# A change to a kernel

A Trainium2 kernel in raw Bass. Each change is traced through the code before it is run; then its result is given, and at the end why.

## The inputs

From the reference program:

~~~python
kernel_name = 'mk_adj_ffn_d1_adj_r2_10da6a'
_drawn_inputs = setup_inputs
def setup_inputs(seed: int=0):
    np.random.seed(seed)
    _w = jnp.asarray
    def _rec_inputs():
        import jax
        import jax.numpy as jnp
        _gk = jax.random.key(seed)
        x = -0.0002928 + 1 * jax.random.normal(jax.random.fold_in(_gk, 1), (128, 64, 128), jnp.float32)
        _a = jax.random.bernoulli(jax.random.fold_in(_gk, 2), 0.125, (64, 64))
        _a = jnp.logical_or(_a, jnp.swapaxes(_a, -1, -2))
        _a = jnp.logical_or(_a, jnp.eye(64, dtype=bool))
        adj = _a.astype(jnp.int32)
        return (x, adj)
    x, adj = _rec_inputs()
    def _L0_gnn_setup():
        import jax, jax.numpy as jnp
        import numpy as np
        ALPHA = 0.2
        key = jax.random.key(seed)
        k1, k2, k3, k4 = jax.random.split(key, 4)
        B, N, Din, Dout = (8, 1024, 128, 128)
        h = jax.random.normal(k1, (B, N, Din), dtype=jnp.float32)
        adj = jax.random.randint(k2, (N, N), 0, 2, dtype=jnp.int32)
        w_bound = float(np.sqrt(6.0 / (Din + Dout)))
        a_bound = float(np.sqrt(6.0 / (2 * Dout + 1)))
        W = jax.random.uniform(k3, (Din, Dout), dtype=jnp.float32, minval=-w_bound, maxval=w_bound)
        a = jax.random.uniform(k4, (2 * Dout, 1), dtype=jnp.float32, minval=-a_bound, maxval=a_bound)
        return {'h': h, 'adj': adj, 'W': W, 'a': a}
    _L0_gnn_all = _L0_gnn_setup()
    _L0_gnn_in = {k: v for k, v in _L0_gnn_all.items() if k in ('W', 'a')}
    del _L0_gnn_all
    def _L0_ffn_setup():
        import jax, jax.numpy as jnp
        import numpy as np
        B, S, D, H, E, K = (8, 4096, 128, 512, 8, 2)
        key = jax.random.key(seed)
        ks = jax.random.split(key, 7)
        s_in = 1.0 / np.sqrt(D)
        s_hid = 1.0 / np.sqrt(H)
        return {'x': jax.random.normal(ks[0], (B, S, D), dtype=jnp.float32), 'Wg': jax.random.uniform(ks[1], (E, D), jnp.float32, -s_in, s_in), 'bg': jax.random.uniform(ks[2], (E,), jnp.float32, -s_in, s_in), 'W1': jax.random.uniform(ks[3], (E, H, D), jnp.float32, -s_in, s_in), 'b1': jax.random.uniform(ks[4], (E, H), jnp.float32, -s_in, s_in), 'W2': jax.random.uniform(ks[5], (E, D, H), jnp.float32, -s_hid, s_hid), 'b2': jax.random.uniform(ks[6], (E, D), jnp.float32, -s_hid, s_hid)}
    _L0_ffn_all = _L0_ffn_setup()
    _L0_ffn_in = {k: v for k, v in _L0_ffn_all.items() if k in ('Wg', 'bg', 'W1', 'b1', 'W2', 'b2')}
    del _L0_ffn_all
    return {'x': x, 'adj': adj, 'L0_gnn_W': _L0_gnn_in['W'], 'L0_gnn_a': _L0_gnn_in['a'], 'L0_ffn_Wg': _L0_ffn_in['Wg'], 'L0_ffn_bg': _L0_ffn_in['bg'], 'L0_ffn_W1': _L0_ffn_in['W1'], 'L0_ffn_b1': _L0_ffn_in['b1'], 'L0_ffn_W2': _L0_ffn_in['W2'], 'L0_ffn_b2': _L0_ffn_in['b2']}
def setup_inputs(seed=0):
    import zlib
    import numpy as np
    out = dict(_drawn_inputs(seed))
    spreads = {}
    factors = {'L0_ffn_b1': 4.006, 'L0_ffn_b2': 3.186}
    for name, (base, spread) in spreads.items():
        noise = np.random.default_rng([zlib.crc32(name.encode()), seed]).standard_normal(out[name].shape)
        drawn = base * np.exp(spread * noise) if base else spread * noise
        out[name] = jnp.asarray(drawn.astype(out[name].dtype))
    for name, factor in factors.items():
        out[name] = (out[name] * factor).astype(out[name].dtype)
    return out
~~~

## The kernel

This version passes the check below. Parts that the changes do not touch are left out, as marked.

~~~python
import concourse.bass as bass
from concourse import mybir
from contextlib import ExitStack
F32 = mybir.dt.float32
F32R = mybir.dt.float32r
BF16 = mybir.dt.bfloat16
I32 = mybir.dt.int32
U32 = mybir.dt.uint32
ALU = mybir.AluOpType
ACT = mybir.ActivationFunctionType
AX = mybir.AxisListType.X
P = 128
NODES = 64
TOKENS = 128 * NODES
D = 128
H = 512
E = 8
SUB = 4
GROUP = SUB * P
GROUPS = TOKENS // GROUP
# ... lines 21 to 23 left out
CAP = TOKENS + GROUP
EPS = 1e-5
SLOPE = 0.2
AHEAD = 4
BATCHES = [slice(0, 1), slice(1, AHEAD)]
BATCH = AHEAD - 1
FULL = TOKENS // GROUP
BUFS = 4
QUADS = 7
POOL_SUMS = 4
PE_SUMS = 7
PE_FIRST = 4
WARM_START, WARM_FIRST = 10, 8
FILL_STEP, FILL_NORM = 3, 8
SURE = 4
SURE_BLOCKS = 2 * SURE
# ... lines 40 to 45 stand in the diff
LEAD = 2
FIRST = 1
HIGH, LOW = 14, 15
C_IDENT = 0
C_BEFORE = C_IDENT + P
C_EXPERT = C_BEFORE + P
C_BASE = C_EXPERT + 2 * SUB * E
C_TOKEN = C_BASE + SUB * E
C_PAD = C_TOKEN + 2 * SUB
C_FULL = C_PAD + SUB
C_END = C_FULL + FULL
def shape_constants(np):
    c = np.zeros((P, C_END), np.float32)
    c[:, C_IDENT:C_IDENT + P] = np.eye(P)
    c[:, C_BEFORE:C_BEFORE + P] = np.triu(np.ones((P, P)), 1)
    c[:, C_EXPERT:C_BASE] = np.tile(np.arange(E), 2 * SUB)
# ... lines 62 to 68 left out
def gnn_moe_kernel(nc, x, adj, w, wt, a, wg_t, bg, w1_t, b1_t, w2_t, b2_t, consts, out):
    ctx = ExitStack()
    with ctx:
# ... lines 72 to 81 left out
        ident = cst[:, C_IDENT:C_IDENT + P]
        expert_no = cst[:, C_EXPERT:C_BASE].rearrange("p (k s e) -> p k s e", k=2, s=SUB)
        ident_b = sb("ident_b", [P, P], BF16)
# ... lines 85 to 91 left out
        w_sb = sb("w_sb", [P, D])
# ... lines 93 to 95 left out
        w_a = sb("w_a", [P, 2, P])
        adj_i = sb("adj_i", [P, P], I32)
        mask_b = sb("mask_b", [P, SUB, P], BF16)
# ... lines 99 to 109 left out
        x_all = sb("x_all", [P, GROUPS, SUB, D])
        bn1 = sb("bn1", [P, BATCH, SUB, 6])
        mv1 = sb("mv1", [P, AHEAD, SUB, 2])
        var1 = sb("var1", [P, AHEAD, SUB])
        rstd1 = sb("rstd1", [P, AHEAD, SUB])
        bn3 = sb("bn3", [P, SUB, 6])
# ... lines 116 to 125 left out
        xn1 = sb("xn1", [P, SUB, D])
        xn1_t = sb("xn1_t", [P, GROUP])
        z = sb("z", [P, SUB, P])
        wh = sb("wh", [P, SUB, D])
        score = sb("score", [P, SUB, P])
        neg_max = sb("neg_max", [P, SUB])
        prob = sb("prob", [P, SUB, P])
        psum_row = sb("psum_row", [P, SUB])
        prob_t = sb("prob_t", [P, SUB, P])
        inv_sum = sb("inv_sum", [P, SUB])
# ... lines 136 to 152 left out
        rank = sb("rank", [P, SUB, E])
# ... lines 154 to 184 left out
        bank = [ctx.enter_context(nc.psum_tensor(f"bank{n}", [P, 512], F32)) for n in range(8)]
        ps_t1, ps_z, ps_wh, ps_tp, ps_av, ps_t3, ps_route, ps_setup = bank
        ps_gate, ps_rank, ps_count = ps_route[:, 0:SUB * E], ps_setup[:, 0:SUB * E], ps_setup[:, 64:64 + E]
# ... lines 188 to 190 left out
        c_w = sem("c_w")
# ... lines 192 to 208 left out
        wa_ok = sem("wa_ok")
        mask_ok = sem("mask_ok")
# ... lines 211 to 220 left out
        rstd1_ok = sem("rstd1_ok")
# ... lines 222 to 229 left out
        xn1_ok = sem("xn1_ok")
        xn1_ps = sem("xn1_ps")
        xn1_t_ok = sem("xn1_t_ok")
        z_ps = sem("z_ps")
        wh_ps = sem("wh_ps")
        z_ok = sem("z_ok")
        wh_ok = sem("wh_ok")
        score_ok = sem("score_ok")
        neg_ok = sem("neg_ok")
        exp_ok = sem("exp_ok")
# ... lines 240 to 242 left out
        inv_ok = sem("inv_ok")
        hrelu_ok = sem("hrelu_ok")
        hexp_ok = sem("hexp_ok")
# ... lines 246 to 249 left out
        xn2_t_ok = sem("xn2_t_ok")
# ... lines 251 to 305 left out
        x_in = [sem(f"x_in{n}") for n in range(LOADS)]
        rows_out = [sem(f"rows_out{q}") for q in range(2)]
        scattered = [sem(f"scattered{b}") for b in range(BUFS)]
        def tiles(ap):
            return ap[:, :].rearrange("p (t j) -> p t j", t=SUB)
        def later(n):
            return not isinstance(n, int) or n > 0
# ... lines 313 to 342 left out
        def _(sp):
            sp.dma_start(a_sb[:, :], a).then_inc(c_a, 16)
            sp.dma_start(cst[:, :], consts).then_inc(c_cst, 16)
            sp.dma_start(x_all[:, 0, :, :], x_groups[0]).then_inc(x_in[0], 16)
# ... lines 347 to 350 left out
            sp.dma_start(w_sb[:, :], w).then_inc(c_w, 16)
            sp.dma_start(x_all[:, 1, :, :], x_groups[1]).then_inc(x_in[1], 16)
            sp.dma_start(wg_sb[:, :], wg_t).then_inc(c_wg, 16)
            sp.dma_start(bg_sb[:, :], bg.partition_broadcast(P)).then_inc(c_bg, 16)
            for g in range(2, LOADS):
                sp.dma_start(x_all[:, g, :, :], x_groups[g]).then_inc(x_in[g], 16)
            with sp.Fori(1, GROUPS // LOADS) as m:
                for n in range(LOADS):
                    sp.wait_ge(x_in[n], 16 * m)
                    sp.dma_start(x_all[:, bass.ds(LOADS * m + n, 1), :, :],
                                 x_groups[bass.ds(LOADS * m + n, 1)].rearrange("g p s d -> p g s d")).then_inc(x_in[n], 16)
# ... lines 362 to 418 left out
        def _(pool):
# ... lines 420 to 426 left out
            for n in range(LOADS):
                pool.wait_ge(x_in[n], 16 * (GROUPS // LOADS))
# ... lines 429 to 432 left out
            def step(t, groups, q, m):
                gr = groups[4]
                if gr is not None:
# ... lines 436 to 445 left out
            def send_rows(i, b, landings=()):
                pool.wait_ge(ys_ok, i + (FIRST + 2))
                pool.sem_inc(stood, 1)
                for t in range(SUB):
                    if t == SUB // 2 and landings:
                        for of, sent in landings:
                            pool.wait_ge(scattered[of], sent * (16 * SUB))
# ... lines 453 to 456 left out
            def pool_sum(g):
                pool.wait_ge(moe_got[g], 16)
                x2 = x_all[:, g, :, :].rearrange("p s d -> p (s d)")
# ... lines 460 to 481 left out
        def _(act):
            nc.scalar.preload_act_table_set("natural_log_exp_and_others")
            act.wait_ge(c_cst, 16)
            nc.scalar.copy(act_scratch[:, :], cst[:, 0:1]).then_inc(yb_ok, FIRST)
            def high_halves(e):
                act.wait_ge(c_w1, 16)
                act.wait_ge(c_w2, 16)
                nc.scalar.copy(w1_hi[:, bass.ds(e, 1), :].rearrange("p e h -> p (e h)"),
                               w1_raw[:, bass.ds(e, 1), :].rearrange("p e h -> p (e h)"))
                nc.scalar.copy(w2_hi[:, bass.ds(e, 1), :, :].rearrange("p e c d -> p (e c d)"),
                               w2_raw[:, bass.ds(e, 1), :, :].rearrange("p e c d -> p (e c d)")).then_inc(hi_ok, 1)
            act.wait_ge(wa_ps, 1)
            nc.scalar.copy(w_a[:, :, :], ps_setup[:, 0:2 * P].rearrange("p (k j) -> p k j", k=2)).then_inc(wa_ok, 1)
            def first_root(b):
                n = BATCHES[b].stop - BATCHES[b].start
                act.wait_ge(var1_ok, b + 1)
                if b > 0:
                    act.wait_ge(rstd1_ok, b)
# ... lines 500 to 502 left out
            def gap_exp(gl):
                act.wait_ge(gap_ok, gl + 1)
                nc.scalar.activation(gap_e[:, :], gap[:, :], ACT.Exp).then_inc(gape_ok, 1)
            def softmax_exp(g1):
                act.wait_ge(neg_ok, g1 + 1)
                if later(g1):
                    act.wait_ge(prob_ps, g1)
                for j in range(SUB):
                    nc.scalar.activation(prob[:, j, :], score[:, j, :], ACT.Exp, bias=neg_max[:, j:j + 1],
                                         accum_out=psum_row[:, j:j + 1]).then_inc(exp_ok, 1)
            def turned_prob(g1):
                act.wait_ge(prob_ps, g1 + 1)
                if later(g1):
                    act.wait_ge(av_ps, g1)
                nc.scalar.copy(prob_t[:, :, :], tiles(ps_tp)).then_inc(prob_t_ok, 1)
            def second_root(gx):
                act.wait_ge(var2_ok, gx + 1)
                n = norms(gx)
                nc.scalar.activation(log2_v[:, 0:n, :], var2[:, 0:n, :], ACT.Ln).then_inc(log2_ok, 1)
                act.wait_ge(log2_ok, gx + 1)
                nc.scalar.activation(root2[:, 0:n, :], log2_v[:, 0:n, :], ACT.Exp, scale=-0.5).then_inc(root2_ok, 1)
            def elu_relu(g1):
                act.wait_ge(av_ps, g1 + 1)
                act.wait_ge(inv_ok, g1 + 1)
                if later(g1):
                    act.wait_ge(u_ok, g1)
                for j in range(SUB):
                    last = nc.scalar.activation(hrelu[:, j, :], tiles(ps_av)[:, j, :], ACT.Relu, scale=inv_sum[:, j:j + 1])
                last.then_inc(hrelu_ok, 1)
            def elu_exp(g1):
                for j in range(SUB):
                    last = nc.scalar.activation(hexp[:, j, :], tiles(ps_av)[:, j, :], ACT.Exp, scale=inv_sum[:, j:j + 1])
                last.then_inc(hexp_ok, 1)
            def second_norm(gx, q):
                act.wait_ge(shift_ok, gx + 1)
                if later(gx - 1):
                    act.wait_ge(rowx_ok, 32 * (gx - 1))
                for j in range(SUB):
                    nc.scalar.activation(xn2[q][:, j, :], x_all[:, bass.ds(gx, 1), j, :].rearrange("p g d -> p (g d)"), ACT.Identity, bias=shift[:, j:j + 1],
                                         scale=rstds[:, bass.ds(gx, 1), 0, j]).then_inc(xn2_ok, 1)
            def turned_norm(gx):
                act.wait_ge(xn2_ps, gx + 1)
# ... lines 545 to 552 stand in the diff
                    softmax_exp(g1)
                if isinstance(t, int) and 0 <= t - HIGH < 2:
                    high_halves(t - HIGH)
                if g1 is not None:
                    turned_prob(g1)
                if gx is not None:
                    second_root(gx)
                if g0 is not None:
                    act.wait_ge(xn1_ps, g0 + 1)
                    if later(g0):
                        act.wait_ge(wh_ps, g0)
                    nc.scalar.copy(xn1_t[:, :], ps_t1[:, :]).then_inc(xn1_t_ok, 1)
                if gl is not None:
                    gap_exp(gl)
                if g1 is not None:
                    elu_relu(g1)
                    elu_exp(g1)
                if g0 is not None:
                    act.wait_ge(z_ps, g0 + 1)
                    if later(g0):
                        act.wait_ge(score_ok, g0)
                    nc.scalar.copy(z[:, :, :], tiles(ps_z)).then_inc(z_ok, 1)
                if gx is not None:
                    second_norm(gx, q)
                if g0 is not None:
                    act.wait_ge(wh_ps, g0 + 1)
                    nc.scalar.copy(wh[:, :, :], tiles(ps_wh)).then_inc(wh_ok, 1)
                if gx is not None:
                    turned_norm(gx)
                if isinstance(t, int) and t + 1 < len(BATCHES):
                    first_root(t + 1)
            def round_x(i):
                act.wait_ge(xs_ps, i + FIRST + 1)
                nc.scalar.copy(xh[:, :], ps_x[:, :]).then_inc(xh_ok, 1)
# ... lines 587 to 597 left out
            def drain():
                last = GROUPS - 1
                softmax_exp(last)
                turned_prob(last)
                second_root(last - 1)
                gap_exp(last - 2)
                elu_relu(last)
                round_x(0)
                elu_exp(last)
                second_norm(last - 1, 0)
# ... lines 608 to 613 left out
                turned_norm(last - 1)
                hidden(0, 0, 1)
                second_root(last)
                hidden(0, 0, 2)
                gap_exp(last - 1)
# ... lines 619 to 621 left out
                second_norm(last, 1)
                turned_norm(last)
# ... lines 624 to 626 left out
                gap_exp(last)
# ... lines 628 to 667 left out
            for g in range(GROUPS):
                act.wait_ge(final_ok, g + 1)
                act.dma_start(out_groups[g], x_all[:, g, :, :]).then_inc(out_ok, 16)
            act.wait_ge(out_ok, 16 * GROUPS)
        @block.vector
        def _(dve):
# ... lines 674 to 697 left out
            last.then_inc(mask_ok, 1)
            def first_stats(b):
                for g in range(BATCHES[b].start, BATCHES[b].stop):
                    dve.wait_ge(x_in[g % LOADS], 16 * (g // LOADS + 1))
# ... lines 702 to 710 left out
                nc.vector.tensor_scalar(var1[:, BATCHES[b], :], mv1[:, BATCHES[b], :, 1], EPS, None, ALU.add).then_inc(var1_ok, 1)
            def first_rstd(b):
                n = BATCHES[b].stop - BATCHES[b].start
                dve.wait_ge(root1_ok, b + 1)
                nc.vector.tensor_tensor(square[:, 0:n, :], root[:, 0:n, :], root[:, 0:n, :], ALU.mult).then_inc(square1_ok, 1)
# ... lines 716 to 719 left out
                nc.vector.scalar_tensor_tensor(rstd1[:, BATCHES[b], :], square[:, 0:n, :], 1.5, root[:, 0:n, :], ALU.add, ALU.mult
                                               ).then_inc(rstd1_ok, 1)
# ... lines 722 to 734 left out
            def add_bases(gr):
                dve.wait_ge(rank_ok, gr + 1)
                nc.vector.tensor_tensor(slot_p[:, :, :, :], chosen[:, :, :, :],
                                        rank[:, None, :, :].to_broadcast([P, 2, SUB, E]), ALU.mult
# ... lines 739 to 743 left out
            def write_slots(gr, q, m):
                dve.wait_ge(slotp_ok, gr + 1)
                if later(m - 2):
                    dve.wait_ge(rows_out[q], 16 * 2 * SUB * (m - 2))
                with nc.allow_low_precision(reason="one term of a sum is a slot's number, the others are zero"):
                    nc.vector.tensor_reduce(slot_i[q][:, :], slot_p[:, :, :, :].rearrange("p k t e -> p (k t) e"),
                                            AX, ALU.add).then_inc(slot_ok, 1)
            def elu_sum(gx):
                dve.wait_ge(hrelu_ok, gx + 1)
                dve.wait_ge(hexp_ok, gx + 1)
                nc.vector.scalar_tensor_tensor(u[:, :, :], hrelu[:, :, :], 1.0, hexp[:, :, :], ALU.add, ALU.min
                                               ).then_inc(u_ok, 1)
            def residual(gx):
                dve.wait_ge(u_ok, gx + 1)
                nc.vector.scalar_tensor_tensor(x_all[:, bass.ds(gx, 1), :, :].rearrange("p g s d -> p (g s) d"),
                                               u[:, :, :], -1.0,
                                               x_all[:, bass.ds(gx, 1), :, :].rearrange("p g s d -> p (g s) d"),
                                               ALU.add, ALU.add).then_inc(x2_ok, 1)
            def second_stats(gx):
                dve.wait_ge(x2_ok, gx + 1)
                dve.sem_inc(met, 1)
                for j in range(SUB):
                    last = nc.vector.bn_stats(bn2[:, j, :], x_all[:, bass.ds(gx, 1), j, :].rearrange("p g d -> p (g d)"))
                last.then_inc(stats2_ok, 1)
            def next_tokens(gl):
                if later(gl):
                    dve.wait_ge(rowid_ok, gl)
                    dve.wait_ge(token_ok, gl)
                nc.vector.tensor_scalar(token_f[:, :, :], token_f[:, :, :], float(GROUP), None, ALU.add).then_inc(token_ok, 1)
            def second_var(gx):
                dve.wait_ge(stats2_ok, gx + 1)
                dve.sem_inc(met, 1)
                for j in range(SUB):
                    last = nc.vector.bn_aggr(mv2[:, j, :], bn2[:, j, :])
                if norms(gx) > 1:
                    for j in range(SUB):
                        last = nc.vector.bn_aggr(mv3[:, j, :], bn3[:, j, :])
                last.then_inc(aggr2_ok, 1)
                dve.wait_ge(aggr2_ok, gx + 1)
                last = nc.vector.tensor_scalar(var2[:, 0, :], mv2[:, :, 1], EPS, None, ALU.add)
                if norms(gx) > 1:
                    last = nc.vector.tensor_scalar(var2[:, 1, :], mv3[:, :, 1], EPS, None, ALU.add)
                last.then_inc(var2_ok, 1)
                if norms(gx) > 1:
                    nc.vector.tensor_copy(mean1[:, bass.ds(gx + AHEAD, 1), :].rearrange("p g s -> p (g s)"), mv3[:, :, 0]
                                          ).then_inc(mean1_ok, 1)
            def choose(gl):
                if not later(gl):
                    dve.wait_ge(c_bg, 16)
                dve.wait_ge(gate_ps, gl + 1)
                gate = ps_gate_late if isinstance(gl, int) and gl >= GROUPS - 2 else ps_gate
                nc.vector.tensor_tensor(logit[:, :, :], gate.rearrange("p (t e) -> p t e", t=SUB),
                                        bg_sb[:, None, :].to_broadcast([P, SUB, E]), ALU.add).then_inc(logit_ok, 1)
                dve.wait_ge(logit_ok, gl + 1)
                dve.sem_inc(met, 1)
                for j in range(SUB):
                    last = nc.vector.max(top[:, j, :], logit[:, j, :])
                last.then_inc(top_ok, 1)
                dve.wait_ge(top_ok, gl + 1)
                nc.vector.tensor_tensor(gap[:, :], top[:, :, 1], top[:, :, 0], ALU.subtract).then_inc(gap_ok, 1)
                for j in range(SUB):
                    last = nc.vector.max_index(top_i[:, j, :], top[:, j, :], logit[:, j, :])
                last.then_inc(topi_ok, 1)
                dve.wait_ge(topi_ok, gl + 1)
                nc.vector.tensor_copy(top_f[:, :, :], top_i[:, :, 0:2].rearrange("p t k -> p k t")).then_inc(topf_ok, 1)
                dve.wait_ge(topf_ok, gl + 1)
                nc.vector.tensor_tensor(chosen[:, :, :, :], expert_no,
                                        top_f[:, :, :, None].to_broadcast([P, 2, SUB, E]), ALU.is_equal
                                        ).then_inc(chosen_ok, 1)
                if later(gl):
                    dve.wait_ge(rowid_ok, gl)
                nc.vector.tensor_tensor(above[:, :], top_f[:, 0, :], top_f[:, 1, :], ALU.is_gt).then_inc(above_ok, 1)
            def choose_both(gl):
                dve.wait_ge(chosen_ok, gl + 1)
                if later(gl):
                    dve.wait_ge(rank_ps, gl)
                nc.vector.tensor_tensor(chosen_b[:, :, :], chosen[:, 0, :, :], chosen[:, 1, :, :], ALU.add
                                        ).then_inc(chosenb_ok, 1)
            def newton_1(gx):
                dve.wait_ge(root2_ok, gx + 1)
                n = norms(gx)
                nc.vector.tensor_tensor(square2[:, 0:n, :], root2[:, 0:n, :], root2[:, 0:n, :], ALU.mult).then_inc(square2_ok, 1)
            def newton_2(gx):
                n = norms(gx)
                dve.wait_ge(square2_ok, 2 * gx + 1)
                nc.vector.scalar_tensor_tensor(square2[:, 0:n, :], square2[:, 0:n, :], -0.5, var2[:, 0:n, :], ALU.mult, ALU.mult
                                               ).then_inc(square2_ok, 1)
            def newton_3(gx):
                n = norms(gx)
                dve.wait_ge(square2_ok, 2 * gx + 2)
                if later(gx):
                    dve.wait_ge(xn2_ok, SUB * gx)
                nc.vector.scalar_tensor_tensor(rstds[:, bass.ds(gx, 1), 0:n, :].rearrange("p g k s -> p (g k) s"), square2[:, 0:n, :],
                                               1.5, root2[:, 0:n, :], ALU.add, ALU.mult).then_inc(rstd2_ok, 1)
            def second_shift(gx):
                dve.wait_ge(rstd2_ok, gx + 1)
                nc.vector.scalar_tensor_tensor(shift[:, :], mv2[:, :, 0], -1.0,
                                               rstds[:, bass.ds(gx, 1), 0, :].rearrange("p g s -> p (g s)"), ALU.mult, ALU.mult
                                               ).then_inc(shift_ok, 1)
            def gap_sum(gl):
                dve.wait_ge(gape_ok, gl + 1)
                nc.vector.tensor_scalar(gap_1[:, :], gap_e[:, :], 1.0, None, ALU.add).then_inc(gap1_ok, 1)
            def first_weight(gl, q, m):
                if later(m + (q - 2)):
                    dve.wait_ge(rows_out[1 - q], 16 * 2 * SUB * (m + (q - 2)))
                dve.wait_ge(gap1_ok, gl + 1)
                nc.vector.reciprocal(rows[1 - q][:, 0, :, WEIGHT], gap_1[:, :]).then_inc(p1_ok, 1)
            def second_weight(gl, q):
                dve.wait_ge(p1_ok, gl + 1)
                nc.vector.tensor_tensor(rows[1 - q][:, 1, :, WEIGHT], gap_e[:, :], rows[1 - q][:, 0, :, WEIGHT], ALU.mult
                                        ).then_inc(p2_ok, 1)
            def row_ids(gl, q):
                dve.wait_ge(token_ok, gl + 1)
                dve.wait_ge(above_ok, gl + 1)
                nc.vector.scalar_tensor_tensor(rows[1 - q][:, 0, :, ID].bitcast(I32), above[:, :], float(TOKENS), token_f[:, 0, :],
# ... lines 859 to 866 stand in the diff
                    add_counts(gr)
                    add_bases(gr)
                    write_slots(gr, q, m)
                if gx is not None and norms(gx) > 1:
                    of = gx + AHEAD
                    dve.wait_ge(x_in[of % LOADS], 16 * (of // LOADS + 1))
                    for j in range(SUB):
                        nc.vector.bn_stats(bn3[:, j, :], x_all[:, bass.ds(gx + AHEAD, 1), j, :].rearrange("p g d -> p (g d)"))
                if gx is not None:
                    elu_sum(gx)
                if g1 is not None:
                    dve.wait_ge(z_ok, g1 + 1)
                    nc.vector.scalar_tensor_tensor(score[:, :, :], z[:, :, :], SLOPE, z[:, :, :], ALU.mult, ALU.max
                                                   ).then_inc(score_ok, 1)
                if g1 is not None:
                    dve.wait_ge(score_ok, g1 + 1)
                    nc.vector.tensor_reduce(neg_max[:, :], score[:, :, :], AX, ALU.max, negate=True).then_inc(neg_ok, 1)
                if gx is not None:
                    residual(gx)
                    second_stats(gx)
                if g0 is not None:
                    if isinstance(t, int) and t < len(BATCHES):
                        first_rstd(t)
                    if isinstance(g0, int) and g0 < AHEAD:
                        dve.wait_ge(rstd1_ok, 1 + (g0 >= BATCHES[1].start))
                        rstd_of, mean_of = rstd1[:, g0:g0 + 1, :], mv1[:, g0:g0 + 1, :, 0]
                    else:
                        dve.wait_ge(rstd2_ok, g0 - AHEAD + 1)
                        dve.wait_ge(mean1_ok, g0 - AHEAD + 1)
                        rstd_of, mean_of = rstds[:, bass.ds(g0 - AHEAD, 1), 1, :], mean1[:, bass.ds(g0, 1), :]
                    if later(g0):
                        dve.wait_ge(xn1_ps, g0)
                    for j in range(SUB):
                        nc.vector.tensor_scalar(xn1[:, j, :], x_all[:, bass.ds(g0, 1), j, :].rearrange("p g d -> p (g d)"),
                                                mean_of[:, :, j], rstd_of[:, :, j],
                                                ALU.subtract, ALU.mult
                                                ).then_inc(xn1_ok, 1)
                if gl is not None:
                    next_tokens(gl)
                if gx is not None:
                    second_var(gx)
                if gl is not None:
                    choose(gl)
                if g1 is not None:
                    dve.wait_ge(exp_ok, SUB * g1 + SUB)
                    if later(g1):
                        dve.wait_ge(hexp_ok, g1)
                    nc.vector.reciprocal(inv_sum[:, :], psum_row[:, :]).then_inc(inv_ok, 1)
                if gl is not None:
                    choose_both(gl)
                if gx is not None:
                    newton_1(gx)
                if gl is not None:
                    gap_sum(gl)
                if gx is not None:
                    newton_2(gx)
                if gl is not None:
                    first_weight(gl, q, m)
                if gx is not None:
                    newton_3(gx)
                if gl is not None:
                    second_weight(gl, q)
                if gx is not None:
                    second_shift(gx)
                if gl is not None:
                    row_ids(gl, q)
# ... lines 933 to 936 left out
            def low_halves(e):
                dve.wait_ge(hi_ok, e + 1)
                for lo, raw, hi in ((w1_lo[:, bass.ds(e, 1), :], w1_raw[:, bass.ds(e, 1), :], w1_hi[:, bass.ds(e, 1), :]),
                                    (w2_lo[:, bass.ds(e, 1), :, :], w2_raw[:, bass.ds(e, 1), :, :],
                                     w2_hi[:, bass.ds(e, 1), :, :])):
                    flat = "p e h -> p (e h)" if raw is not None and len(raw.shape) == 3 else "p e c d -> p (e c d)"
                    last = nc.vector.tensor_tensor(lo.rearrange(flat), raw.rearrange(flat), hi.rearrange(flat).bitcast(F32),
                                                   ALU.subtract)
                last.then_inc(lo_ok, 1)
            def low_x(i):
                dve.wait_ge(xh_ok, i + 1)
                nc.vector.tensor_tensor(xl[:, :], ps_x[:, :], xh[:, :].bitcast(F32), ALU.subtract).then_inc(xl_ok, 1)
# ... lines 949 to 952 left out
            def weigh(i, b, sent):
# ... lines 954 to 956 left out
                if later(sent):
                    dve.wait_ge(scattered[b], sent * (16 * SUB))
                nc.vector.tensor_tensor(ys[b][:, :, :], tiles(ps_yt), meta[:, bass.ds(kept, 1), :, 0].rearrange("p n t -> p (n t)")
                                        [:, :, None].to_broadcast([P, SUB, D]), ALU.mult)
                nc.vector.tensor_copy(ysi[b][:, :], meta[:, bass.ds(kept, 1), :, 1].rearrange("p n t -> p (n t)").bitcast(I32)
                                      ).then_inc(ys_ok, 1)
            def halve(i, c):
# ... lines 964 to 972 left out
                nc.vector.tensor_tensor(hl[:, c, :], hr[c], hh[:, c, :].bitcast(F32), ALU.subtract
# ... lines 974 to 988 left out
            def block_table():
                dve.wait_ge(count_ok, GROUPS)
                nc.vector.tensor_scalar(blocks_i[:, :], count_f[:, GROUPS, :], 0.5 * GROUP - 0.5, 1.0 / GROUP, ALU.add, ALU.mult
# ... lines 992 to 994 left out
                nc.vector.tensor_tensor(blocks_r[:, :], blocks_i[:, :], sure[:, :], ALU.subtract).then_inc(blocks_ok, 1)
# ... lines 996 to 998 left out
                nc.vector.tensor_tensor_scan(until_f[:, :], ones8[:, :], blocks_m[:, :], float(SURE_BLOCKS), ALU.mult, ALU.add).then_inc(blocks_ok, 1)
                dve.wait_ge(blocks_ok, 4)
                nc.vector.tensor_copy(until_i[:, 0:E], until_f[:, :]).then_inc(table_ok, 1)
            def drain():
# ... lines 1003 to 1045 left out
                first_weight(last, 1 - q, (t + 1) // 2)
                second_weight(last, 1 - q)
                row_ids(last, 1 - q)
# ... lines 1049 to 1056 left out
            nc.vector.tensor_scalar(until_i[:, E:E + 1], until_f[:, E - 1:E], 0.5, 0.75 - FULL, ALU.mult, ALU.add
# ... lines 1058 to 1061 left out
            nc.vector.scalar_tensor_tensor(blocks_f[:, 0:1], pairs_f[:, :], -2.0, until_f[:, E - 1:E], ALU.mult, ALU.add
                                           ).then_inc(blocks_ok, 1)
            dve.wait_ge(blocks_ok, 7)
            nc.vector.tensor_scalar(until_i[:, E + 1:E + 2], blocks_f[:, 0:1], float(BUFS * QUADS + 1), None, ALU.subtract
                                    ).then_inc(pairs_ok, 1)
            nc.vector.tensor_scalar(late_f[:, :, :], count_f[:, 2:GROUPS:2, E - 2:E], float(GROUP - 1), 1.0 / GROUP, ALU.add, ALU.mult
                                    ).then_inc(late_ok, 1)
            dve.wait_ge(late_ok, 1)
            nc.vector.tensor_scalar(late_i[:, :, :], late_f[:, :, :], 0.5 - 0.5 / GROUP, None, ALU.subtract).then_inc(late_ok, 1)
# ... lines 1071 to 1088 left out
            def low_sum(g):
                dve.wait_ge(moe_got[g], 16)
                x2 = x_all[:, g, :, :].rearrange("p s d -> p (s d)")
# ... lines 1092 to 1097 left out
            for g in range(GROUPS):
                dve.wait_ge(moe_got1[g], 16)
                x2 = x_all[:, g, :, :].rearrange("p s d -> p (s d)")
# ... lines 1101 to 1110 left out
        def _(pe):
            def warm(n):
                for _ in range(n):
                    nc.tensor.matmul(tiles(ps_tp), ones_b[:, :], ones_b[:, None, :].to_broadcast([P, SUB, P]), start=True, stop=True)
# ... lines 1115 to 1122 left out
            def fill(tile, n):
                for _ in range(n):
                    nc.tensor.matmul(tiles(tile), ident_b[:, :], mask_b[:, :, :], start=True, stop=True)
            def prob_turns(g1):
                if later(g1):
                    pe.wait_ge(prob_t_ok, g1)
                fill(ps_tp, FILL_STEP)
                for j in range(SUB):
                    pe.wait_ge(exp_ok, SUB * g1 + (j + 1))
                    last = nc.tensor.transpose(tiles(ps_tp)[:, j, :], prob[:, j, :], ident)
                last.then_inc(prob_ps, 1)
            def attend(g1):
                pe.wait_ge(prob_t_ok, g1 + 1)
                pe.wait_ge(wh_ok, g1 + 1)
                if later(g1):
                    pe.wait_ge(hexp_ok, g1)
                for j in range(SUB):
                    last = nc.tensor.matmul(tiles(ps_av)[:, j, :], prob_t[:, j, :], wh[:, j, :], start=True, stop=True)
                last.then_inc(av_ps, 1)
            def rank(gl):
                pe.wait_ge(chosenb_ok, gl + 1)
                if later(gl):
                    pe.wait_ge(count_ok, gl)
                nc.tensor.matmul(ps_rank, before_b[:, :], chosen_b[:, :, :], start=True, stop=False)
                for j in range(SUB - 1):
                    nc.tensor.matmul(ps_rank[:, (j + 1) * E:SUB * E].rearrange("p (t e) -> p t e", e=E), ones_b[:, :],
                                     chosen_b[:, j:j + 1, :].to_broadcast([P, SUB - 1 - j, E]), start=False, stop=False)
                for j in range(SUB):
                    last = nc.tensor.matmul(ps_count, ones_b[:, :], chosen_b[:, j, :], start=False, stop=j == SUB - 1)
                last.then_inc(rank_ps, 1)
            def norm_turns(gx, q):
                for j in range(SUB):
                    pe.wait_ge(xn2_ok, SUB * gx + (j + 1))
                    last = nc.tensor.transpose(tiles(ps_t3)[:, j, :], xn2[q][:, j, :], ident)
                last.then_inc(xn2_ps, 1)
            def gates(gx, tile):
                pe.wait_ge(xn2_t_ok, gx + 1)
                if later(gx):
                    pe.wait_ge(logit_ok, gx)
                else:
                    pe.wait_ge(c_wg, 16)
                for j in range(SUB):
# ... lines 1165 to 1207 stand in the diff
                    fill(ps_t3, FILL_NORM)
                    norm_turns(gx, q)
                    gates(gx, ps_gate)
            def transpose_x(i):
                pe.wait_ge(xs_in, 16 * (i + 1))
                for t in range(SUB):
                    last = nc.tensor.transpose(ps_x[:, t * P:(t + 1) * P], xs[:, t, 0:D], ident)
                last.then_inc(xs_ps, 1)
            def transpose_y(i):
                pe.wait_ge(yb_ok, i + (FIRST + 1))
                pe.wait_ge(ys_ok, i + (1 + FIRST))
                for t in range(SUB):
                    last = nc.tensor.transpose(ps_yt[:, t * D:(t + 1) * D], yb[:, t * P:(t + 1) * P], ident)
                last.then_inc(yt_ps, 1)
            def hidden(i, e, c):
# ... lines 1223 to 1249 left out
            def drain():
                last = GROUPS - 1
                prob_turns(last)
                attend(last)
                pe.wait_ge(xn1_t_ok, GROUPS)
                transpose_x(0)
                rank(last - 2)
                pe.wait_ge(lo_ok, 1)
                pe.wait_ge(z_ok, GROUPS)
                hidden(0, 0, 0)
                hidden(0, 0, 1)
                pe.wait_ge(xn2_t_ok, last - 1)
                norm_turns(last - 1, 0)
                hidden(0, 0, 2)
                pe.wait_ge(hexp_ok, GROUPS)
                hidden(0, 0, 3)
                pe.wait_ge(count_ok, last - 1)
                gates(last - 1, ps_gate_late)
                transpose_x(1)
                result(0, 0, 0)
                rank(last - 1)
                result(0, 0, 1)
                norm_turns(last, 1)
                result(0, 0, 2)
                pe.wait_ge(count_ok, last)
                gates(last, ps_gate_late)
# ... lines 1276 to 1278 left out
                rank(last)
# ... lines 1280 to 1300 left out
            for g in pe_groups:
                tile = sum_banks[g - PE_FIRST][:, :]
                pe.wait_ge(moe_got[g], 16)
                nc.tensor.matmul(tile, ident, x_all[:, g, :, :].rearrange("p s d -> p (s d)"), start=True, stop=False)
                nc.tensor.matmul(tile, ident, moe_in(0, g), start=False, stop=True).then_inc(pe_sum_ok, 1)
# ... lines 1306 to 1333 left out
~~~

## The check

Each version is built for the chip and then run in the instruction-level simulator with its race detector on. The run must end, and the outputs must be finite and agree with the reference within bounds. A version can fail by a data race, a semaphore race, a deadlock, NaN or inf, wrong values, a read of memory that it has not written, or a refusal by the build. The simulator fills memory that was never written with NaN and refuses most reads of bytes that still belong to an earlier tile. The race detector takes semaphore waits and drains, with what follows from them, as order. Queue order serves between TensorE's matmuls and transposes, except in the row-tile case below; on another engine it does not order a compute instruction's write after an earlier compute instruction's read, whatever the distance. It also counts as data races, when nothing orders them, two engines on one PSUM bank and 32-partition quadrant, reads included; two matmuls from different row tiles of one tiling mode into one bank and quadrant; and two Pool instructions in which different Q7 cores both read or both write the same 16 partitions, the cores being counted from each operand's start partition. A wait on an engine's compute instruction covers its earlier compute instructions. Most reads of SBUF or PSUM bytes last written under another tensor's name are refused, padding included.

## Change 1, to the kernel above

~~~diff
--- before.py
+++ after.py
@@ -40,6 +40,7 @@
 SURE_GROUPS = 11
 MOST_BLOCKS = TOKENS * 2 // GROUP + 2 * E
 STAGES = 5
+FILLING = range(2, 4)
 MASKED = -1e30
 META = 4
 LOADS = 4
@@ -545,8 +546,37 @@
                 if later(gx):
                     act.wait_ge(gate_ps, gx)
                 nc.scalar.copy(xn2_t[:, :], ps_t3[:, :]).then_inc(xn2_t_ok, 1)
+            def turned_first(g0):
+                act.wait_ge(xn1_ps, g0 + 1)
+                if later(g0):
+                    act.wait_ge(wh_ps, g0)
+                nc.scalar.copy(xn1_t[:, :], ps_t1[:, :]).then_inc(xn1_t_ok, 1)
+            def turned_z(g0):
+                act.wait_ge(z_ps, g0 + 1)
+                if later(g0):
+                    act.wait_ge(score_ok, g0)
+                nc.scalar.copy(z[:, :, :], tiles(ps_z)).then_inc(z_ok, 1)
+            def turned_wh(g0):
+                act.wait_ge(wh_ps, g0 + 1)
+                nc.scalar.copy(wh[:, :, :], tiles(ps_wh)).then_inc(wh_ok, 1)
+            def filling_step(g0, g1, gx, gl, q):
+                turned_first(g0)
+                second_root(gx)
+                if gl is not None:
+                    gap_exp(gl)
+                softmax_exp(g1)
+                second_norm(gx, q)
+                turned_prob(g1)
+                turned_norm(gx)
+                elu_relu(g1)
+                elu_exp(g1)
+                turned_z(g0)
+                turned_wh(g0)
             def step(t, groups, q, m):
                 g0, g1, gx, gl, _ = groups
+                if t in FILLING:
+                    filling_step(g0, g1, gx, gl, q)
+                    return
                 if isinstance(t, int) and t == 0:
                     first_root(0)
                 if g1 is not None:
@@ -859,8 +889,51 @@
                                                ALU.mult, ALU.add)
                 nc.vector.scalar_tensor_tensor(rows[1 - q][:, 1, :, ID].bitcast(I32), above[:, :], -float(TOKENS), token_f[:, 1, :],
                                                ALU.mult, ALU.add).then_inc(rowid_ok, 1)
+            def first_norm(g0):
+                dve.wait_ge(rstd1_ok, 2)
+                dve.wait_ge(xn1_ps, g0)
+                for j in range(SUB):
+                    nc.vector.tensor_scalar(xn1[:, j, :], x_all[:, g0, j, :], mv1[:, g0, j, 0:1], rstd1[:, g0, j:j + 1],
+                                            ALU.subtract, ALU.mult).then_inc(xn1_ok, 1)
+            def filling_step(g0, g1, gx, gl, q, m):
+                if gl is not None:
+                    choose(gl)
+                    choose_both(gl)
+                first_norm(g0)
+                elu_sum(gx)
+                residual(gx)
+                of = gx + AHEAD
+                dve.wait_ge(x_in[of % LOADS], 16 * (of // LOADS + 1))
+                for j in range(SUB):
+                    nc.vector.bn_stats(bn3[:, j, :], x_all[:, of, j, :])
+                second_stats(gx)
+                if gl is not None:
+                    next_tokens(gl)
+                second_var(gx)
+                dve.wait_ge(z_ok, g1 + 1)
+                nc.vector.scalar_tensor_tensor(score[:, :, :], z[:, :, :], SLOPE, z[:, :, :], ALU.mult, ALU.max
+                                               ).then_inc(score_ok, 1)
+                newton_1(gx)
+                dve.wait_ge(score_ok, g1 + 1)
+                nc.vector.tensor_reduce(neg_max[:, :], score[:, :, :], AX, ALU.max, negate=True).then_inc(neg_ok, 1)
+                newton_2(gx)
+                if gl is not None:
+                    gap_sum(gl)
+                newton_3(gx)
+                if gl is not None:
+                    first_weight(gl, q, m)
+                second_shift(gx)
+                if gl is not None:
+                    second_weight(gl, q)
+                    row_ids(gl, q)
+                dve.wait_ge(exp_ok, SUB * g1 + SUB)
+                dve.wait_ge(hexp_ok, g1)
+                nc.vector.reciprocal(inv_sum[:, :], psum_row[:, :]).then_inc(inv_ok, 1)
             def step(t, groups, q, m):
                 g0, g1, gx, gl, gr = groups
+                if t in FILLING:
+                    filling_step(g0, g1, gx, gl, q, m)
+                    return
                 if isinstance(t, int) and t == 0:
                     first_stats(0)
                 if gr is not None:
@@ -1165,43 +1238,63 @@
                     last = nc.tensor.matmul(tile[:, j * E:(j + 1) * E], xn2_t[:, j * P:(j + 1) * P], wg_sb[:, :],
                                             start=True, stop=True)
                 last.then_inc(gate_ps, 1)
+            def norm_turn(g0):
+                if later(g0):
+                    pe.wait_ge(xn1_t_ok, g0)
+                for j in range(SUB):
+                    pe.wait_ge(xn1_ok, SUB * g0 + (j + 1))
+                    last = nc.tensor.transpose(tiles(ps_t1)[:, j, :], xn1[:, j, :], ident)
+                last.then_inc(xn1_ps, 1)
+            def pair_scores(g0):
+                pe.wait_ge(xn1_t_ok, g0 + 1)
+                if later(g0):
+                    pe.wait_ge(z_ok, g0)
+                else:
+                    pe.wait_ge(wa_ok, 1)
+                    pe.wait_ge(mask_ok, 1)
+                nc.tensor.matmul(ps_z[:, :], ident_b[:, :], mask_b[:, :, :], start=True, stop=False)
+                nc.tensor.matmul(ps_z[:, :], w_a[:, 1, :], xn1_t[:, :], start=False, stop=False)
+                for j in range(SUB):
+                    last = nc.tensor.matmul(tiles(ps_z)[:, j, :], xn1_t[:, j * P:(j + 1) * P], w_a[:, 0, :],
+                                            start=False, stop=j == SUB - 1)
+                last.then_inc(z_ps, 1)
+            def projection(g0):
+                if later(g0):
+                    pe.wait_ge(wh_ok, g0)
+                else:
+                    pe.wait_ge(c_w, 16)
+                for j in range(SUB):
+                    last = nc.tensor.matmul(tiles(ps_wh)[:, j, :], xn1_t[:, j * P:(j + 1) * P], w_sb[:, :],
+                                            start=True, stop=True)
+                last.then_inc(wh_ps, 1)
+            def filling_step(g0, g1, gx, gl, q):
+                norm_turn(g0)
+                if gl is not None:
+                    rank(gl)
+                pair_scores(g0)
+                prob_turns(g1)
+                if later(gx):
+                    pe.wait_ge(xn2_t_ok, gx)
+                norm_turns(gx, q)
+                attend(g1)
+                gates(gx, ps_gate)
+                projection(g0)
             def step(t, groups, q, m):
                 g0, g1, gx, gl, _ = groups
+                if t in FILLING:
+                    filling_step(g0, g1, gx, gl, q)
+                    return
                 if g1 is not None:
                     prob_turns(g1)
                 if g0 is not None:
-                    if later(g0):
-                        pe.wait_ge(xn1_t_ok, g0)
-                    for j in range(SUB):
-                        pe.wait_ge(xn1_ok, SUB * g0 + (j + 1))
-                        last = nc.tensor.transpose(tiles(ps_t1)[:, j, :], xn1[:, j, :], ident)
-                    last.then_inc(xn1_ps, 1)
+                    norm_turn(g0)
                 if g1 is not None:
                     attend(g1)
                 if gl is not None:
                     rank(gl)
                 if g0 is not None:
-                    pe.wait_ge(xn1_t_ok, g0 + 1)
-                    if later(g0):
-                        pe.wait_ge(z_ok, g0)
-                    else:
-                        pe.wait_ge(wa_ok, 1)
-                        pe.wait_ge(mask_ok, 1)
-                    nc.tensor.matmul(ps_z[:, :], ident_b[:, :], mask_b[:, :, :], start=True, stop=False)
-                    nc.tensor.matmul(ps_z[:, :], w_a[:, 1, :], xn1_t[:, :], start=False, stop=False)
-                    for j in range(SUB):
-                        last = nc.tensor.matmul(tiles(ps_z)[:, j, :], xn1_t[:, j * P:(j + 1) * P], w_a[:, 0, :],
-                                                start=False, stop=j == SUB - 1)
-                    last.then_inc(z_ps, 1)
-                if g0 is not None:
-                    if later(g0):
-                        pe.wait_ge(wh_ok, g0)
-                    else:
-                        pe.wait_ge(c_w, 16)
-                    for j in range(SUB):
-                        last = nc.tensor.matmul(tiles(ps_wh)[:, j, :], xn1_t[:, j * P:(j + 1) * P], w_sb[:, :],
-                                                start=True, stop=True)
-                    last.then_inc(wh_ps, 1)
+                    pair_scores(g0)
+                    projection(g0)
                 if gx is not None:
                     if later(gx):
                         pe.wait_ge(xn2_t_ok, gx)
~~~

### Trace

1. Hunks in order.
- H1: adds `FILLING = range(2, 4)`.
- H2 (ACT): adds `turned_first`, `turned_z`, `turned_wh` and `filling_step`, and a branch in `step`. Touches ps_t1, ps_z, ps_wh, xn1_t, z, wh and the order of all ACT helpers.
- H3 (DVE): adds `first_norm`, `filling_step` and a branch. Touches xn1, u, x_all, bn3, bn2, score, neg_max, square2, inv_sum and the gating tiles.
- H4 (PE): factors out `norm_turn`, `pair_scores` and `projection`, and adds `filling_step` and a branch. Touches banks ps_t1, ps_z, ps_wh, ps_tp, ps_t3, ps_av, ps_route and ps_setup.

2. Indices. The drain calls `softmax_exp(last)`, `second_root(last - 1)` and `gap_exp(last - 2)`, which gives g1=t-1, gx=t-2, gl=t-3, gr=t-4. So t=2 has (2,1,0,None) and t=3 has (3,2,1,0). gr is None in both, so omitting `add_counts` and its companions loses nothing. `first_root(t+1)` and `first_rstd(t)` apply only for t<2, and `high_halves` only for t=14 and 15. The tail of the DVE `step` (lines 933 to 936) is left out, so whether it holds something for t=2 or 3 cannot be read.

3. Does `t in FILLING` behave inside a runtime loop? For an int it is plain. For a symbolic t, Python compares it with 2 and 3 by equality, and what that yields depends on the left-out loop and the builder's value class. The lines that pass t are not printed; this stays an open risk, not a finding.

4. Progress at t=2.
- DVE: `first_norm(2)` waits rstd1_ok 2 and xn1_ps 2, both from earlier steps. `elu_sum(0)` waits hrelu_ok 1 and hexp_ok 1 from ACT step 1. `second_var(0)` follows. Score(1) waits z_ok 2, from ACT step 1.
- PE: `norm_turn(2)` waits xn1_t_ok 2 and xn1_ok up to 12.
- ACT: `turned_first(2)` waits xn1_ps 3 and wh_ps 2, then `second_root(0)` waits var2_ok 1, already issued before score.
- DVE `newton_1(0)` waits root2_ok 1, then neg_ok reaches 2; ACT `softmax_exp(1)` proceeds. DVE reaches shift_ok 1 without needing exp.
- ACT `second_norm(0)`; PE has passed `pair_scores(2)` (xn1_t_ok 3, z_ok 2) and `prob_turns(1)` (prob_t_ok 1, exp_ok 8), then runs `norm_turns(0)`.
- ACT `turned_prob(1)` has prob_ps 2, and `turned_norm(0)` has xn2_ps 1. PE `attend(1)` has prob_t_ok 2, wh_ok 2 and hexp_ok 1; `gates(0)` has xn2_t_ok 1; `projection(2)` has wh_ok 2.
- DVE inv_sum waits exp_ok 8 and hexp_ok 1. ACT `elu_relu(1)` has av_ps 2, inv_ok 2 and u_ok 1; `turned_z(2)` has z_ps 3 and score_ok 2; `turned_wh(2)` has wh_ps 3. Every wait is met.

5. Progress at t=3.
- DVE `choose(0)` waits gate_ps 1, supplied by PE step 2. `choose_both(0)` gives chosenb_ok 1. `first_norm(3)` needs xn1_ps 3.
- PE `norm_turn(3)`, then `rank(0)` on chosenb_ok 1, then `pair_scores(3)` on z_ok 3, from the end of ACT step 2.
- ACT `turned_first(3)` needs wh_ps 3; `second_root(1)` needs var2_ok 2, whose DVE chain needs hrelu_ok 2 and x_in[1] at 32; `gap_exp(0)` needs gap_ok 1.
- DVE score(2) needs z_ok 3; `newton_1(1)` root2_ok 2; neg_ok becomes 3; `gap_sum(0)` needs gape_ok 1, which ACT issues before its softmax. `newton_3(1)` needs xn2_ok 4, from step 2.
- PE `gates(1)` needs logit_ok 1, given at the start of DVE step 3, and ACT `turned_norm(1)` needs gate_ps 1. No cycle appears.

6. Handover to t=4. ACT `softmax_exp(3)` wants neg_ok 4, DVE score(3) wants z_ok 4 from the end of ACT step 3, and PE `prob_turns(3)` wants prob_t_ok 3. xn1 for g0=4 wants rstd2_ok 1 and mean1_ok 1. All counts keep their former number of increments per group.

7. Could xn1_t or wh be overwritten early, since projection now runs last on PE? `act.wait_ge(wh_ps, g0)` covers both readers of xn1_t from the previous group. wh(2) is written after wh_ps 3, and `projection(2)` is behind `attend(1)` in the TensorE queue, which read wh. Ordered.

8. Score and softmax tiles. Score(2) overwrites what exp(1) read: DVE waited exp_ok 8 at the end of step 2. Its own max-reduce is covered too, as exp followed neg_ok 2. z(2) waits score_ok 2. inv_sum waits `hexp_ok, g1`, and that later ACT instruction covers the Relu reads. psum_row's next write follows ACT's inv_ok wait.

9. DVE tiles with reuse on the same engine. bn3 is written before `second_stats`, whose stats2_ok is waited by `second_var`, so its read is ordered. The bn3 rewrite at t=3 comes after aggr2_ok 1. mv2 is rewritten in `second_var(1)` and was read by `second_shift(0)`; the wait on x2_ok 2 is on a later DVE instruction and covers it. u's rewrite at t=3 follows x2_ok 1. square2 and var2 have self-waits between uses. token_f's in-place add follows x2_ok as it did, and row_ids waits token_ok and above_ok.

10. ACT reuse. log2_v: Ln(1) follows Exp(0), because root2_ok 1 led to shift_ok 1, which ACT waited for. root2 is rewritten after var2_ok 2, an increment later in DVE's queue than `newton_3(0)`. shift(1) waits xn2_ok 4 through `newton_3`. gap and gap_e follow gape_ok and gap_ok.

11. PSUM. ps_t1 is guarded by xn1_t_ok, ps_z by z_ok, ps_tp by prob_t_ok, ps_av by hexp_ok, ps_route by logit_ok and ps_t3 by xn2_t_ok (for gx=0 the old code also wrote it unwaited). Rank's start=True clears only ps_setup's bits; per the Trainium skill's page on PSUM, the clear spans that bank alone, and scores live in ps_z. The grouping inside ps_z is moved unchanged: the mask matmul starts it, and the rest accumulate before any other PE write there.

12. Operand shapes. `mv1[:, g0, j, 0:1]` and `rstd1[:, g0, j:j + 1]` are [128,1] fp32 pointer scalars in SBUF, and `x_all[:, g0, j, :]` is [128,128]. rstd1_ok 2 covers both batches, groups 2 and 3 included. `x_all[:, of, j, :]` has of=4 and 5, with x_in[0] and x_in[1] at 32; SP's m=1 trip issues those loads.

13. Weighing. The two reordered steps keep counts, guards and arithmetic, and no cycle or unordered reuse was found. The riskiest new access is the write of xn1_t by `turned_first` at the head of ACT's step with projection now last on PE; `act.wait_ge(wh_ps, g0)` closes it. What remains is the membership test on a possibly symbolic t and the unseen DVE tail. The forecast is a pass.

Verdict before the run: it passes the check (chance of passing: 84 in 100).

### Result

The version passed the check. It also gave the right result on a Trainium2 chip.

## Why change 1 passed

A near version failed with a data race:

~~~text
RaceCondition: Single-core race (core 0)
READ(bn3) without proper synchronization with prior op WRITE(bn3) which is DVE instruction #82, but this READ is only synchronized with DVE instructions through #81.
Prior Instruction I-2860 : DVE BNStats wait:S[x_in0]>=32 out=[dt.float32@bn3_set:[[24, 128], [1, 6]]] in=[dt.float32@x_all_set+2048:[[8192, 128], [1, 128]]] 
Current Instruction I-2870 : DVE BNStatsAggregate out=[dt.float32@mv3_set:[[8, 128], [1, 2]]] in=[dt.float32@bn3_set:[[24, 128], [1, 6]]] 
~~~

From that version to this one:

~~~diff
--- before.py
+++ after.py
@@ -903,9 +903,9 @@
                 elu_sum(gx)
                 residual(gx)
-                second_stats(gx)
                 of = gx + AHEAD
                 dve.wait_ge(x_in[of % LOADS], 16 * (of // LOADS + 1))
                 for j in range(SUB):
                     nc.vector.bn_stats(bn3[:, j, :], x_all[:, of, j, :])
+                second_stats(gx)
                 if gl is not None:
                     next_tokens(gl)
~~~

The place where this could most easily have broken is `bn3` in the DVE `filling_step`. Its four `bn_stats(bn3[:, j, :], ...)` writes carry no increment of their own; their reader is `bn_aggr(mv3[:, j, :], bn3[:, j, :])` in `second_var`, on the same engine. The checker does not take DVE queue order as order for that read, and the Trainium skill's VectorE page also says the DRAIN does not make a same-engine read-after-write safe.

In this version the writes stand before `second_stats(gx)`. That helper ends in `last.then_inc(stats2_ok, 1)`, and `second_var` opens with `dve.wait_ge(stats2_ok, gx + 1)`. By the check's rule, a wait on an engine's compute instruction covers its earlier compute instructions, so the wait covers all four `bn3` writes.

The near version called `second_stats(gx)` first. The `stats2_ok` increment then preceded the `bn3` writes, and the wait covered nothing after it. The message says so: the read is synchronized with DVE "only ... through #81", while the write of `bn3` is #82, I-2860, which waits `S[x_in0]>=32`, the `of = 4` load at `gx` 0. The reader is I-2870, writing `mv3`.

The ordinary `step` has the same protection: its `bn3` block comes before `second_stats(gx)`.

The trace in hindsight. The forecast was right. Step 9 decided it: `bn3` is written before `second_stats`, whose `stats2_ok` is waited by `second_var`; it is the exact line that the near run tests. Step 13 nevertheless ranked `xn1_t` as the riskiest access. Step 10's "root2 is rewritten after var2_ok 2, an increment later in DVE's queue than `newton_3(0)`" is also sound: a wait on a later compute instruction's increment covers an earlier compute instruction of that engine, and `shift_ok` 1 already gave the same order. Steps 2 and 3 rested on left-out lines: the pass settles for the check that neither the unseen DVE tail nor the test `t in FILLING` breaks it.

To carry over. When a VectorE sequence is reordered, check that each write without its own increment still precedes the instruction whose increment its reader waits for, even when writer and reader share the engine.
